# A change to a kernel

A Trainium2 kernel in raw Bass. Each change is traced through the code before it is run; then its result is given, and at the end why.

## The inputs

From the reference program:

~~~python
kernel_name = 'mk_seq_postln_d1_jaxref_r4_95c1f3'
~~~

The reference program's inputs, by name, type and shape:

~~~text
L0_attn_x: float32 [8, 1024, 256]
L0_attn_w_q: float32 [256, 256]
L0_attn_s_q: float32 []
L0_attn_b_q: float32 [256]
L0_attn_w_k: float32 [256, 256]
L0_attn_s_k: float32 []
L0_attn_b_k: float32 [256]
L0_attn_w_v: float32 [256, 256]
L0_attn_s_v: float32 []
L0_attn_b_v: float32 [256]
L0_attn_w_o: float32 [256, 256]
L0_attn_s_o: float32 []
L0_attn_b_o: float32 [256]
L0_ffn_w_gate: float32 [704, 256]
L0_ffn_w_up: float32 [704, 256]
L0_ffn_w_down: float32 [256, 704]
~~~

## The kernel

This version passes the check below. Parts that the changes do not touch are left out, as marked.

~~~python
import itertools
import math
from contextlib import ExitStack
from dataclasses import dataclass
from typing import Callable
import concourse.bass as bass
from concourse import mybir
F32 = mybir.dt.float32
F32R = mybir.dt.float32r
BF16 = mybir.dt.bfloat16
ALU = mybir.AluOpType
ACT = mybir.ActivationFunctionType
AX = mybir.AxisListType
P = 128
BANK = 512
NB, S, H = 8, 1024, 256
T = NB * S
NH, D = 16, 16
I = 704
BLK = 16
HC = H // P
GH = 4
NG = NH // GH
AV = 32
GP = GH // 2
HALF = P // 2
PARTS_Q = (0, 0, 1)
PARTS_K = (0, 1, 0)
SLOTS = len(PARTS_Q)
DV = D + 1
# ... lines 31 to 37 left out
PAIRS = 3
LOADS = 16 * 4 * SLOTS
NGR = NB * NG
READY = NGR - NG - 1
QH = S // BANK
# ... lines 43 to 55 left out
PRODUCTS = ((0, 0), (0, 1), (1, 0))
# ... lines 57 to 65 left out
class At:
    def __init__(self, r, k, unroll):
        self.r, self.k, self.u = r, k, unroll
    def plus(self, d):
        return At(self.r, self.k + d, self.u)
# ... lines 71 to 78 left out
    def ok(self, n):
        return self.r is not None or 0 <= self.k < n
# ... lines 81 to 89 left out
def wait(eng, sem, n):
    if isinstance(n, int):
        if n > 0:
            eng.wait_ge(sem, n)
    else:
        assert n.min_val > 0
        eng.wait_ge(sem, n)
class Chain:
    def __init__(self, eng, sem, per_step, i):
        self.eng, self.sem, self.n, self.per, self.i = eng, sem, 0, per_step, i
# ... lines 100 to 107 left out
def max_column(u):
    half, pair, t = max_tile_at(u)
    return (half * GP + pair) * (S // P) + t
class MaximaOut:
    def __init__(self, turned_rows, mrow, turned, parted, arrived):
        self.turned_rows, self.mrow, self.turned, self.parted, self.arrived = turned_rows, mrow, turned, parted, arrived
    def turn(self, nc, dve, negmax, i):
        wait(dve, self.parted, i.lin(2))
        nc.vector.transpose(self.turned_rows[:, :], negmax[:, i.slot(RING)]).then_inc(self.turned, 1)
    def part(self, nc, pool, i):
        pool.wait_ge(self.turned, i.lin(1, 1))
        wait(pool, self.arrived, i.lin(ARRIVED))
        nc.gpsimd.tensor_copy(self.mrow[:, 0], self.turned_rows[:, :]).then_inc(self.parted, 1)
        pool.wait_ge(self.parted, i.lin(2, 1))
        nc.gpsimd.tensor_tensor(self.mrow[:, 1], self.turned_rows[:, :], self.mrow[:, 0].bitcast(F32),
                                ALU.subtract).then_inc(self.parted, 1)
    def into_stack(self, sp, qs, i):
        sp.wait_ge(self.parted, i.lin(2, 2))
        for part in range(2):
            rows = qs[KR + part:P:HALF, i.slot(RING)].bitcast(F32).rearrange("a j (t b q) -> a (j t) b q", b=P // BQ,
                                                                             q=BQ)
            for b in range(P // BQ):
                sp.dma_start(rows[:, :, b, :], self.mrow[b * BQ:(b + 1) * BQ, part].bitcast(F32)
                             ).then_inc(self.arrived, 16)
def build(nc, x, w_q, s_q, b_q, w_k, s_k, b_k, w_v, s_v, b_v, w_o, s_o, b_o, w_gate, w_up, w_down, out):
    x_tok = x.rearrange("b s h -> (b s) h")
    out_tok = out.rearrange("b s h -> (b s) h")
    qk_dram = nc.dram_tensor("qk_parts", [2, 2, NB, H, S], F32, kind="Internal").ap()
# ... lines 136 to 148 stand in the diff
        amax_w = sb("amax_w", [P, 3, 8 * H // BLK])
        rcp_w = sb("rcp_w", [P, 3, 8 * H // BLK])
        numbers = sb("numbers", [P, 5])
        qs = sb("qs", [P, RING, GP, S], F32R)
        ks = sb("ks", [P, RING, GP, S], F32R)
        stack_in = [sem(f"stack_in{j}") for j in range(RING)]
        negmax = sb("negmax", [P, RING, MU])
        halfmax = sb("halfmax", [P, 2, QH, MU])
        turned_rows = sb("turned_rows", [P, MU])
        mrow = sb("mrow", [P, 2, MU], F32R)
        craw = sb("craw", [P, QH, BANK])
        sums = sb("sums", [GH * SB, QH, BANK // SB])
        maxima_out = MaximaOut(turned_rows, mrow, sem("mrow_turned"), sem("mrow_parted"), sem("mrow_in"))
        qk_stored = [sem(f"qk_stored{j}") for j in range(2)]
        craw_ready = sem("craw_ready")
        craw_stored = [sem(f"craw_stored{j}") for j in range(QH)]
        rden_ready = sem("rden_ready")
        rden_stored = sem("rden_stored")
        pair_in = [sem(f"pair_in{j}") for j in range(PAIRS)]
        passing_stored = sem("passing_stored")
        weights_in = [sem(f"weights_in{j}") for j in range(4)]
        qk_consts_in = [sem(f"qk_consts_in{j}") for j in range(2)]
# ... lines 171 to 174 left out
        wt_psum = sem("wt_psum")
        wt_ready = sem("wt_ready")
        wt_split = sem("wt_split")
        scales_done = sem("scales_done")
        with ExitStack() as inner:
# ... lines 180 to 190 stand in the diff
        room = sb("room", [P, PR * GH * BANK])
# ... lines 192 to 205 stand in the diff
            def _(sp):
                first.sync(sp)
                second.sync(sp)
                third.sync(sp, range(TILES_RUN))
            @block.gpsimd
# ... lines 211 to 221 left out
                first.scalar(act)
                second.scalar(act)
                third.scalar(act, range(FILL, TILES_RUN))
            @block.vector
            def _(dve):
# ... lines 227 to 233 stand in the diff
    TJ = C // P
    MAX_FROM = S // C + 3
    MAX_PER = 4
    TURN = MAX_FROM + MU // MAX_PER
# ... lines 238 to 241 left out
    MX, QK, VV = 2, 4, 6
    w_nat = (vals[:, LAST:].rearrange("p t h d -> p (t h d)")[:, 0:4 * HC * H]
             .rearrange("p (m c h) -> p m c h", m=4, c=HC))
    xh = qs[:, 2].rearrange("p j n -> p (j n)").rearrange("p (s c n) -> p s c n", s=2, c=HC)
    wqk = sb("wqk", [P, 2, 2, HC, H], F32R)
    xin = sb("xin", [P, 2, TJ, H])
    wv = sb("wv", [P, 2, HC, H], F32R)
    xl = sb("xl", [P, 2, HC, C], F32R)
    qf = sb("qf", [P, 2, C])
    parts = sb("parts", [P, 2, 4, 2, C], F32R)
# ... lines 252 to 265 left out
    qk_split = sem("qk_split")
# ... lines 267 to 271 left out
    def w_bank(m):
        return (MX, MX + 1, VV, MX)[m]
# ... lines 274 to 297 left out
    def sync(sp):
        def load_weights(m):
            sp.dma_start(w_nat[:, m], ws[m].rearrange("(c p) i -> p c i", p=P)).then_inc(weights_in[m], 16)
# ... lines 301 to 315 left out
        def stage_weights(job):
# ... lines 317 to 322 left out
            dst = staged(job).rearrange("p (c i) -> p c i", c=src.shape[1])
            sp.dma_start(dst, src).then_inc(stage_in, 16)
        for i in chunks():
# ... lines 326 to 329 left out
            for m in range(4):
                sp.wait_ge(qk_split, i.lin(4, m + 1))
                half = qk_dram[m // 2].rearrange("t b (c p) n -> b c p t n", p=P)
                half = half[bass.ds(i.turn(2, 1), 1), m % 2, :, :, i.slot(2) * C:(i.slot(2) + 1) * C]
# ... lines 334 to 353 left out
        for half in range(2):
# ... lines 355 to 360 left out
    def tensor(pe):
        def weights_by_input(m):
# ... lines 363 to 365 left out
            for c in range(HC):
                for o in range(HC):
                    last = nc.tensor.transpose(ps[:, w_bank(m), c * H + o * P:c * H + (o + 1) * P],
                                               w_nat[:, m, o, c * P:(c + 1) * P], ident[:, :])
            last.then_inc(wT_psum, 1)
        def transpose_x(i):
            pe.wait_ge(x_in[i.slot(2)], i.turn(2, 16, 16))
            wait(pe, x_split, i.lin(1))
            for c in range(HC):
                for j in range(TJ):
                    last = nc.tensor.transpose(ps[:, c, j * P:(j + 1) * P],
                                               xin[:, i.slot(2), j, c * P:(c + 1) * P], ident[:, :])
            last.then_inc(xT_psum, 1)
        def max_unit(i, k):
# ... lines 380 to 382 left out
            group, t, pair, bank = unit_at(u)
            if u % MU == 0:
                pe.wait_ge(stack_in[group], LOADS)
            wait(pe, max_read, u)
            for half in range(2):
                rows = slice(half * HALF, half * HALF + KR)
                last = nc.tensor.matmul(ps[:, MX + half, :], qs[rows, group, pair, t * P:(t + 1) * P],
                                        ks[rows, group, pair, bank * BANK:(bank + 1) * BANK],
                                        start=True, stop=True)
            last.then_inc(max_psum, 1)
        def queries_and_keys(i, m):
            wait(pe, qk_float, i.lin(4, m - 1))
            for n, (a, b) in enumerate(PROJECTED):
# ... lines 396 to 398 left out
                for c in range(HC):
                    last = nc.tensor.matmul(ps[:, QK + m % 2, :], wqk[:, a, m // 2, c, (m % 2) * P:(m % 2 + 1) * P],
                                            x_half[:, i.slot(2), c, :], start=n == 0 and c == 0,
                                            stop=n == len(PROJECTED) - 1 and c == HC - 1)
            last.then_inc(qk_psum, 1)
        def values(i, j):
            if j % 2 == 0:
                wait(pe, v_ready, i.lin(2, j // 2 - 1))
            for n, (a, b) in enumerate(PRODUCTS):
                x_half = xl if a else xh
                for c in range(HC):
                    last = nc.tensor.matmul(ps[:, VV + j // 2, (j % 2) * H:(j % 2 + 1) * H],
                                            x_half[:, i.slot(2), c, j * P:(j + 1) * P], wv[:, b, c, :],
                                            start=n == 0 and c == 0, stop=n == len(PRODUCTS) - 1 and c == HC - 1)
            if j % 2 == 1:
                last.then_inc(v_psum, 1)
# ... lines 415 to 450 left out
    def scalar(act):
        def copy_x(i):
            act.wait_ge(xT_psum, i.lin(1, 1))
            if i.plus(2).ok(NCH):
                load_chunk(act, i.plus(2))
            wait(act, v_psum, i.lin(2, -2))
# ... lines 457 to 463 stand in the diff
            act.wait_ge(qk_psum, i.lin(4, m + 1))
            wait(act, qk_split, i.lin(4, m - 1))
            nc.scalar.activation(qf[:, m % 2], ps[:, QK + m % 2, :], ACT.Identity,
                                 bias=b_col[:, m // 2, m % 2:m % 2 + 1],
                                 scale=s_all[:, m // 2:m // 2 + 1])
            nc.scalar.activation(parts[:, i.slot(2), m, 0], ps[:, QK + m % 2, :], ACT.Identity,
                                 bias=b_col[:, m // 2, m % 2:m % 2 + 1],
                                 scale=s_all[:, m // 2:m // 2 + 1]).then_inc(qk_float, 1)
# ... lines 472 to 475 left out
        for i in chunks():
# ... lines 477 to 480 left out
            wait(act, qk_stored[i.slot(2)], i.turn(2, 64))
            if i.k == 0:
                act.wait_ge(qk_consts_in[0], 32)
            copy_qk(i, 0)
            copy_qk(i, 1)
            if i.k == 0:
                copy_x(i.plus(1))
                act.wait_ge(qk_consts_in[1], 32)
            copy_qk(i, 2)
            copy_qk(i, 3)
    def vector(dve):
        def take_max(i, k):
            u = units(i)[k]
            if u is not None:
                group, t, pair, bank = unit_at(u)
                dve.wait_ge(max_psum, u + 1)
                both = halfmax[:, group, bank].rearrange("p (a n) -> p a n", a=2)
                nc.vector.tensor_reduce(both[:, :, pair * (S // P) + t:pair * (S // P) + t + 1], ps[:, MX:MX + 2, :],
# ... lines 499 to 503 left out
            nc.vector.tensor_tensor(whole, first, second, ALU.min).then_inc(max_whole, 1)
        def split_x(i):
            dve.wait_ge(xh_ready, i.lin(1, 1))
            nc.vector.tensor_tensor(xl[:, i.slot(2)], ps[:, 0:2, :], xh[:, i.slot(2)].bitcast(F32),
# ... lines 508 to 514 stand in the diff
            p = parts[:, i.slot(2), m]
            dve.wait_ge(qk_float, i.lin(4, m + 1))
            nc.vector.tensor_tensor(p[:, 1], qf[:, m % 2], p[:, 0].bitcast(F32),
                                    ALU.subtract).then_inc(qk_split, 1)
        def weight_scales(which):
# ... lines 520 to 524 left out
            if piece < 2:
# ... lines 526 to 528 left out
                nc.vector.tensor_reduce(amax_w[0:np_, job, blocks], w[:, blocks], AX.X, ALU.max,
                                        apply_absolute_value=True).then_inc(scales_done, 1)
                return
            dve.wait_ge(scales_done, 4 * job + 2)
            nc.vector.tensor_scalar(amax_w[0:np_, job, 0:nb], amax_w[0:np_, job, 0:nb], 1.0 / 6.0, 1e-12,
                                    ALU.mult, ALU.max).then_inc(scales_done, 1)
            dve.wait_ge(scales_done, 4 * job + 3)
            nc.vector.reciprocal(rcp_w[0:np_, job, 0:nb], amax_w[0:np_, job, 0:nb]).then_inc(scales_done, 1)
        def values(i, n):
            dve.wait_ge(v_psum, i.lin(2, n + 1))
            for j in (2 * n, 2 * n + 1):
                last = nc.vector.scalar_tensor_tensor(
                    out=vals[:, i.k * TJ + j, :, 0:D],
                    in0=ps[:, VV + n, (j % 2) * H:(j % 2 + 1) * H].rearrange("p (h d) -> p h d", d=D),
                    scalar=s_all[:, 2:3], in1=b_row[:, 0].rearrange("p (h d) -> p h d", d=D),
                    op0=ALU.mult, op1=ALU.add)
            last.then_inc(v_ready, 1)
        split_weights(0)
        split_x(At(None, 0, 2))
        split_weights(1)
        split_weights(2)
        for i in chunks():
            if i.k == TURN:
# ... lines 552 to 557 stand in the diff
            take_max(i, 1)
            split_qk(i, 1)
            if i.k == 0:
                split_x(i.plus(1))
                dve.wait_ge(vo_consts_in, 64)
# ... lines 563 to 577 left out
def ffn_weight_jobs(wgu, wd):
    np_ = wgu.shape[0]
    return [(wgu[:, 0].rearrange("p j (n e) -> p (j n) e", e=BLK), np_, 8 * H // BLK),
            (wgu[:, 1].rearrange("p j (n e) -> p (j n) e", e=BLK), np_, 8 * H // BLK),
            (wd[:, :, :].rearrange("p c (n e) -> p (c n) e", e=BLK), P, HC * I // BLK)]
def invert_sums(nc, dve, i, sums, craw_stored, rden_ready):
    for qh in range(QH):
        dve.wait_ge(craw_stored[qh], i.lin(32, 32))
    nc.vector.reciprocal(sums[:, :, :], sums[:, :, :]).then_inc(rden_ready, 1)
def store_rden(sp, i, rden_dram, sums, rden_ready, rden_stored):
    sp.wait_ge(rden_ready, i.lin(1, 1))
    n = i.lin(1)
# ... lines 590 to 609 stand in the diff
    part = (PARTS_Q, PARTS_K)[side][j]
    for half in range(2):
        src = groups[part, bass.ds(i.lin(1), 1), half].rearrange("x d j n -> (x d) j n")
        at = half * HALF + j * D
        eng.dma_start(stack[at:at + D, n].bitcast(F32), src).then_inc(stack_in[n], 16)
def load_stacks(eng, i, qk_dram, qs, ks, stack_in):
    for side, stack in enumerate((qs, ks)):
        for j in range(len(PARTS_Q)):
# ... lines 618 to 624 stand in the diff
    SRING = 3
    MX, SC, PV = 0, 4, 7
    WB = I // 8
    FQ_PER_GROUP = 6
    FQ_STEPS = 6 * (2 * len(MIDS) + 5)
# ... lines 630 to 634 left out
    score_psum = sem("score_psum")
    prob_ready = sem("prob_ready")
    pv_done = sem("pv_done")
    fq_chain = sem("fq_chain")
    passing_in = sem("passing_in")
    passing_ready = sem("passing_ready")
# ... lines 641 to 644 left out
    BARE = (NGR - 1) * ST - AHEAD
    BARE_BANKS = (0, 2, 3, 4)
    WT = 5
# ... lines 648 to 668 left out
    def blocks():
        tile, quarter, last = 0, 0, GH * (BARE + 1)
# ... lines 671 to 718 left out
    def sync(sp):
        projections_done(sp)
        def store(i, qh):
            sp.wait_ge(craw_ready, i.lin(QH, qh + 1))
            n = i.lin(1)
            sp.dma_start(ctx_dram[bass.ds(n % NG, 1), :, bass.ds((n // NG) * S + qh * BANK, BANK)]
                         .rearrange("a p n -> (a p) n"), craw[:, qh]).then_inc(craw_stored[qh], 16)
            if qh == 0:
                wait(sp, rden_stored, i.lin(16 * QH))
            sp.dma_start(sums[:, qh], craw[D:P:AV, qh, :].rearrange("h (s n) -> h s n", s=SB)
                         ).then_inc(craw_stored[qh], 16)
        def load_passing(p):
            done = (p // (NG) + 1) * NG
# ... lines 732 to 743 stand in the diff
                load_stacks(sp, i.plus(2), qk_dram, qs, ks, stack_in)
            if i.k == 0:
                for j in range(2):
                    sp.dma_start(wgu[:, j], ffn_ws[j].rearrange("(j p) h -> p j h", p=WB)).then_inc(ffn_w_in[j], 16)
                sp.dma_start(wd[:, :, :], ffn_ws[2].rearrange("(c p) i -> p c i", p=P)).then_inc(ffn_w_in[2], 16)
            if i.plus(-1).ok(NGR):
                store_rden(sp, i.plus(-1), rden_dram, sums, rden_ready, rden_stored)
            if i.plus(-NG - 1).ok(READY):
                store_passing(i.k - NG - 1)
            if i.ok(NGR):
                store(i, 0)
            if i.plus(-NG).ok(READY):
                load_passing(i.k - NG)
# ... lines 757 to 765 stand in the diff
        def max_bank(i, u, bank):
            if u == 0 and bank == 0:
                pe.wait_ge(stack_in[i.slot(RING)], i.turn(RING, LOADS, LOADS))
            if max_number(i, u, bank) >= 4:
                pe.wait_ge(max_read, reads_done[max_number(i, u, bank) - 4])
            half, pair, t = max_tile_at(u)
            rows = slice(half * HALF, half * HALF + KR)
            nc.tensor.matmul(ps[:, MX + max_number(i, u, bank) % 4, :],
                             qs[rows, i.slot(RING), pair, t * P:(t + 1) * P],
                             ks[rows, i.slot(RING), pair, bank * BANK:(bank + 1) * BANK],
                             start=True, stop=True).then_inc(max_psum, 1)
        def score_tile(i, s, n):
# ... lines 778 to 780 left out
            wait(pe, prob_ready, i.lin(ST * GH, scores_due(i, s, n)))
            ended = number(i, s) // KT - 1
            if 0 <= ended < TURNS and number(i, s) * GH + n == turn_tile(ended):
                pe.wait_ge(craw_ready, ended + 1)
# ... lines 785 to 789 left out
            qh, kt = divmod(s, KT)
            pair, half = divmod(score_order(i, s)[n], 2)
# ... lines 792 to 803 left out
        def values(step, quarters):
            i, s = step_at(step)
            qh, kt = divmod(s, KT)
            cols = slice(quarters.start * QUARTER, quarters.stop * QUARTER)
            if quarters.start == 0:
                pe.wait_ge(prob_ready, i.lin(ST * GH, (s + 1) * GH))
                if kt == 0 and row(i, s) > 0:
                    if row(i, s) <= TURNS:
                        pe.wait_ge(prob_ready, turn_tile(row(i, s) - 1) - SRING + 1)
                    else:
                        wait(pe, craw_ready, i.lin(QH, qh))
                if i.k == 0 and s == 0:
                    pe.wait_ge(v_ready, 2 * (T // BANK))
            for h in range(GH):
                last = nc.tensor.matmul(ps[h * AV:h * AV + DV, value_banks[row(i, s)], cols],
# ... lines 819 to 821 left out
            if quarters.stop == GH:
                last.then_inc(pv_done, 1)
        def weights_across(n):
# ... lines 825 to 830 left out
            if piece == 0:
                wait(pe, wt_split, u)
            for j in range(4 * piece, 4 * piece + 4):
                last = nc.tensor.transpose(ps[:, WT + j // 4, (j % 4) * WB:(j % 4 + 1) * WB],
                                           wgu[:, m, j, c * P:(c + 1) * P], ident[0:WB, 0:WB])
            if piece == PIECES - 1:
                last.then_inc(wt_psum, 1)
# ... lines 838 to 855 left out
        for half in range(2):
            values(NGR * ST - 1, range(2 * half, 2 * half + 2))
    def scalar(act):
# ... lines 859 to 869 left out
        for i in groups():
            for s in range(ST):
                j, t = (i.plus(1), 0) if s == ST - 1 else (i, s + 1)
                before, qh = (i, s // KT - 1) if s else (i.plus(-1), QH - 1)
# ... lines 874 to 886 left out
    def vector(dve):
        def take_max(i, u, halves):
            column, at = max_column(u), MX + max_number(i, u, 0) % 4
            if len(halves) > 1:
                dve.wait_ge(max_psum, max_number(i, u, QH - 1) + 1)
# ... lines 892 to 898 left out
        def whole_max(i):
# ... lines 900 to 902 left out
            dve.wait_ge(max_read, reads_done[max_number(i, MU - 1, QH - 1)])
            nc.vector.tensor_tensor(whole, first, second, ALU.min).then_inc(max_whole, 1)
        def weights_across(u):
# ... lines 906 to 908 left out
            high, low = (wguT[:, part, c, m * I:(m + 1) * I].rearrange("p (b n) -> p b n", b=2)
                         for part in range(2))
            nc.vector.tensor_copy(high, across).then_inc(wt_ready, 1)
            dve.wait_ge(wt_ready, u + 1)
            nc.vector.tensor_tensor(low, across, high.bitcast(F32), ALU.subtract).then_inc(wt_split, 1)
# ... lines 914 to 935 left out
    def gpsimd(pool):
# ... lines 937 to 944 left out
        def pass_pair(p):
            pool.wait_ge(passing_in, 80 * (p + 1))
            nc.gpsimd.tensor_tensor(passing[:, 0], passing[:, 0], passing[:, 2],
                                    ALU.mult).then_inc(passing_ready, 1)
# ... lines 949 to 954 stand in the diff
            nc.gpsimd.tensor_tensor(sums[:, :, :], sums[:, :, :],
                                    numbers[:, 4:5].unsqueeze(2).to_broadcast([P, QH, BANK // SB]),
                                    ALU.pow).then_inc(rden_ready, 1)
        def next_maxima():
            if group[0] >= 2:
                invert(At(None, group[0] - 2, RING))
            maxima_out.part(nc, pool, At(None, group[0], RING))
            group[0] += 1
            if 0 <= group[0] - 2 - NG < READY:
# ... lines 964 to 966 left out
        pool.wait_ge(scales_done, 12)
        for job in range(3):
            pool.wait_ge(ffn_w_in[job], 16)
        for job, half in itertools.product(range(3), range(2)):
# ... lines 971 to 975 left out
            rcp = rcp_w[0:np_, job, blocks].unsqueeze(2).to_broadcast([np_, nb, BLK])
# ... lines 977 to 980 left out
            for m, (mid, gain) in enumerate(MIDS):
                dst = mag if m == 0 else tmp
# ... lines 983 to 993 left out
def feed_buffers(sb):
    IC = (I + P - 1) // P
# ... lines 996 to 1006 left out
    hg = sb("hg", [P, I])
    hq = sb("hq", [P, I])
    hT = sb("hT", [P, IC, P])
    fin = sb("fin", [P, 2, H])
# ... lines 1011 to 1017 stand in the diff
    U = 7
    NBX, NBH = H // BLK, I // BLK
    RDEN_IN, RDEN_OUT = 6, 8
    RAW = 2 * READY
    def takes(room):
        taken = [0]
        def take(*shape):
            at = taken[0]
            taken[0] = at + math.prod(shape)
            part = room[:, at:taken[0]]
            return part if len(shape) == 1 else part.rearrange("p (a b) -> p a b", a=shape[0])
# ... lines 1029 to 1047 left out
    sems = {name: sem(name) for name in names}
# ... lines 1049 to 1051 left out
    def due(eng, name, n):
        wait(eng, sems[name], min(n, NT) if isinstance(n, int) else n)
    def each(ks):
        return (At(None, k, U) for k in ks)
    def sync(sp, ks):
        def load(t):
            p = t.k // 2
# ... lines 1059 to 1080 stand in the diff
                    due(sp, "fin_ready", t.lin(1, 1))
                else:
                    sp.wait_ge(sems["last_ready"], 1)
                sp.dma_start(out_tok[bass.ds(t.lin(P), P), :], fin[:, t.slot(2)]
                             ).then_inc(stored[t.slot(2)], 16)
        for j in range(2):
            sp.wait_ge(stored[j], 16 * (NT // 2))
    def part_of(t, c):
        return slice(0, P) if c < IC - 1 else slice(t.slot(2) * HALF, (t.slot(2) + 1) * HALF)
    def across(t, c):
        if c < IC - 1:
            return slice(0, P), slice(c * P, (c + 1) * P)
        return slice(0, part_of(t, c).stop), slice(I - part_of(t, c).stop, I)
    def tensor(pe, ks, cs=range(HC)):
        def output_projection(t):
            pair, half = t.k // 2, t.k % 2
            if 0 in cs:
                if t.k < RAW:
                    pe.wait_ge(pair_in[pair % PAIRS], pair_loads(pair))
# ... lines 1100 to 1108 stand in the diff
            due(pe, "xqT_ready", t.lin(1, 1))
            due(pe, "h_made", t.lin(1))
            for n0 in range(0, 2 * I, BANK):
                n1 = min(n0 + BANK, 2 * I)
                for n, (a, b) in enumerate(PRODUCTS):
                    for c in range(HC):
                        last = nc.tensor.matmul(ps[:, GU + n0 // BANK, 0:n1 - n0], xqT[:, a, c, :],
                                                wguT[:, b, c, n0:n1], start=n == 0 and c == 0,
                                                stop=n == len(PRODUCTS) - 1 and c == HC - 1)
                if n0 < I <= n1:
                    last.then_inc(sems["gate_psum"], 1)
            last.then_inc(sems["up_psum"], 1)
        def h_by_width(t):
            due(pe, "hq_ready", t.lin(1, 1))
            for c in (4, 5, 0, 1, 2, 3):
                rows, columns = across(t, c)
                last = nc.tensor.transpose(ps[rows, HT + c // 4, (c % 4) * P:(c % 4 + 1) * P],
                                           hq[:, columns], ident[:, :])
                if c in (3, IC - 1):
                    last.then_inc(sems["hT_psum"], 1)
        def wd_across(n):
            pe.wait_ge(wt_ready, 2 * HC + n)
            for c in (2 * n, 2 * n + 1):
                for tile in range(1 if c < IC - 1 else 2):
                    rows, columns = across(At(None, tile, U), c)
                    if tile == 1:
                        pe.wait_ge(craw_ready, QH * NGR)
                    for o in range(HC):
                        last = nc.tensor.transpose(
                            ps[rows, DN[tile], (c % 2) * H + o * P:(c % 2) * H + (o + 1) * P],
                            wd[:, o, columns], ident[:, :])
            last.then_inc(wt_psum, 1)
        def down(t):
# ... lines 1142 to 1144 left out
            for c in (4, 0, 1, 2, 3):
                if c in (4, 0):
                    pe.wait_ge(sems["hT_ready"], t.lin(2, 1 if c == 4 else 2))
                last = nc.tensor.matmul(ps[:, DN[t.slot(2)], 0:H], hT[:, c, :], wdT[:, c, :],
                                        start=c == 4, stop=False)
            last.then_inc(sems["dn_read"], 1)
# ... lines 1151 to 1156 left out
        def x1_by_width(t):
            due(pe, "xq_ready", t.lin(1, 1))
            due(pe, "xqT_ready", t.lin(1))
            wait(pe, sems["hT_ready"], min(t.lin(2, 1 - 2 * 3), 2 * NT))
            for c in range(HC):
                last = nc.tensor.transpose(x_across[:, c * P:(c + 1) * P], xq[:, c * P:(c + 1) * P],
                                           ident[:, :])
            last.then_inc(sems["xt_psum"], 1)
# ... lines 1165 to 1172 left out
    def scalar(act, ks, lags=range(10)):
# ... lines 1174 to 1178 left out
        def output(t):
# ... lines 1180 to 1183 left out
            wait(act, stored[t.slot(2)], t.turn(2, 16))
# ... lines 1185 to 1217 left out
        def bend_h(t):
# ... lines 1219 to 1224 left out
            nc.scalar.activation(hm[:, n], bend_of_h[:, :], ACT.Identity,
                                 bias=numbers[:, 3:4]).then_inc(sems["hm_ready"], 1)
        def copy_wd(n):
            act.wait_ge(wt_psum, 2 * HC + n + 1)
            whole = min(2, IC - 1 - 2 * n)
            last = nc.scalar.activation(wdT[:, 2 * n:2 * n + whole, :],
                                        ps[:, DN[0], 0:whole * H].rearrange("p (c o) -> p c o", o=H), ACT.Copy)
            for tile in range(0 if whole == 2 else 2):
                rows = part_of(At(None, tile, U), IC - 1)
                last = nc.scalar.activation(wdT[rows, IC - 1, :], ps[rows, DN[tile], H:2 * H], ACT.Copy)
            last.then_inc(wt_ready, 1)
        def copy_xqT(t):
            due(act, "xt_psum", t.lin(1, 1))
            due(act, "up_psum", t.lin(1))
            nc.scalar.activation(xqT[:, 0].rearrange("p c n -> p (c n)"), x_across,
                                 ACT.Copy).then_inc(sems["xqT_high"], 1)
# ... lines 1241 to 1247 left out
    def vector(dve, ks):
# ... lines 1249 to 1276 left out
        for i in each(ks):
# ... lines 1278 to 1292 left out
            if on1:
                due(dve, "wo_psum", t1.lin(1, 1))
                pair, half = t1.k // 2, t1.k % 2
                if t1.k < RAW:
                    dve.wait_ge(pair_in[pair % PAIRS], pair_loads(pair))
                else:
# ... lines 1299 to 1305 stand in the diff
                nc.vector.tensor_tensor(xqT[:, 1].rearrange("p c n -> p (c n)"), x_across,
                                        xqT[:, 0].rearrange("p c n -> p (c n)").bitcast(F32),
                                        ALU.subtract).then_inc(sems["xqT_ready"], 1)
            if on2 or on4:
                which = slice(0 if on4 else NBH, NBH + NBX if on2 else NBH)
# ... lines 1311 to 1323 left out
            if on2:
# ... lines 1325 to 1327 left out
                nc.vector.tensor_tensor(xg[:, :], xn[:, :], xm[:, :],
                                        ALU.subtract).then_inc(sems["xgrid_ready"], 1)
# ... lines 1330 to 1338 left out
            if t4.k == NT - 1:
                due(dve, "hsum_ready", t4.lin(1, 1))
                due(dve, "hq_ready", t4.lin(1))
                nc.vector.tensor_tensor(hg[:, :], hn[:, n4], hm[:, n4], ALU.subtract).then_inc(sems["hgrid_ready"], 1)
                due(dve, "hgrid_ready", t4.lin(1, 1))
                wait(dve, sems["hT_psum"], t4.lin(2))
                nc.vector.tensor_tensor(by(hq[:, :]), by(hg[:, :]), hs[:, n4, 1].unsqueeze(2).to_broadcast([P, NBH, BLK]),
                                        ALU.mult).then_inc(sems["hq_ready"], 1)
            if on3:
# ... lines 1348 to 1350 left out
                nc.vector.tensor_tensor(h[:, :], sg[:, :], up, ALU.mult).then_inc(sems["h_made"], 1)
# ... lines 1352 to 1355 left out
            if t7.k == NT - 1:
                due(dve, "rstd2_ready", t7.lin(1, 1))
                wait(dve, stored[t7.slot(2)], t7.turn(2, 16))
                nc.vector.tensor_scalar(fin[:, t7.slot(2)], z[:, t7.slot(2)], mv[:, second(t7), 0:1],
                                        rstd[:, second(t7), 1:2], ALU.subtract, ALU.mult).then_inc(sems["last_ready"], 1)
    def gpsimd(pool, ks):
        def power(t, n, chain, name):
            link = Chain(pool, sems[chain], 1, t)
            link(nc.gpsimd.tensor_tensor(rstd[:, n, 0:1], mv[:, n, 1:2], numbers[:, 0:1], ALU.add))
            nc.gpsimd.tensor_tensor(rstd[:, n, 1:2], rstd[:, n, 0:1], numbers[:, 1:2],
                                    ALU.pow).then_inc(sems[name], 1)
            link.close()
        for i in each(ks):
# ... lines 1369 to 1377 stand in the diff
                due(pool, "mv1_ready", t.lin(1, 1))
                due(pool, "x1_ready", t.lin(1))
                power(t, 0, "pow1_chain", "rstd1_ready")
            t = i.plus(-2)
            if t.ok(NT):
                due(pool, "xgrid_ready", t.lin(1, 1))
                due(pool, "xt_psum", t.lin(1))
                nc.gpsimd.tensor_tensor(xq[:, :].rearrange("p (n e) -> p n e", e=BLK),
                                        xg[:, :].rearrange("p (n e) -> p n e", e=BLK),
                                        xs[:, t.slot(2), 1].unsqueeze(2).to_broadcast([P, NBX, BLK]),
                                        ALU.mult).then_inc(sems["xq_ready"], 1)
            t = i.plus(-4)
            if t.ok(NT - 1):
                due(pool, "hsum_ready", t.lin(1, 1))
                nc.gpsimd.tensor_tensor(hg[:, :], hn[:, t.slot(2)], hm[:, t.slot(2)],
                                        ALU.subtract).then_inc(sems["hgrid_ready"], 1)
                due(pool, "hgrid_ready", t.lin(1, 1))
                wait(pool, sems["hT_psum"], t.lin(2))
                nc.gpsimd.tensor_tensor(hq[:, :].rearrange("p (n e) -> p n e", e=BLK),
                                        hg[:, :].rearrange("p (n e) -> p n e", e=BLK),
                                        hs[:, t.slot(2), 1].unsqueeze(2).to_broadcast([P, NBH, BLK]),
                                        ALU.mult).then_inc(sems["hq_ready"], 1)
# ... lines 1400 to 1424 left out
~~~

## The check

Each version is built for the chip and then run in the instruction-level simulator with its race detector on. The run must end, and the outputs must be finite and agree with the reference within bounds. A version can fail by a data race, a semaphore race, a deadlock, NaN or inf, wrong values, a read of memory that it has not written, or a refusal by the build. The simulator fills memory that was never written with NaN and refuses most reads of bytes that still belong to an earlier tile.

## Change 1, to the kernel above

~~~diff
--- before.py
+++ after.py
@@ -136,13 +136,15 @@
     ctx_dram = nc.dram_tensor("ctx_raw", [NG, P, T], F32, kind="Internal").ap()
     rden_dram = nc.dram_tensor("rden", [NH, T], F32, kind="Internal").ap()
     ready_dram = nc.dram_tensor("ready", [READY, P, 2 * HC * 2 * P], F32, kind="Internal").ap()
+    plus_dram = nc.dram_tensor("plus_ready", [READY, P, HC * 2 * P], F32, kind="Internal").ap()
     with ExitStack() as ctx:
         sb = lambda name, shape, dt=F32: ctx.enter_context(nc.sbuf_tensor(name, shape, dt))
         sem = lambda name: ctx.enter_context(nc.semaphore(name))
         local = lambda inner: lambda name, shape, dt=F32: inner.enter_context(nc.sbuf_tensor(name, shape, dt))
         ps = ctx.enter_context(nc.psum_tensor("ps", [P, 8, BANK], F32))
         ident = sb("ident", [P, P])
-        wT = sb("wT", [P, 2, HC, H])
+        wT = sb("wT", [P, HC, H])
+        wo_half = sb("wo_half", [P, 2, HC, H], F32R)
         s_all = sb("s_all", [P, 4])
         b_col = sb("b_col", [P, 2, HC])
         b_row = sb("b_row", [P, 2, H])
@@ -180,11 +182,12 @@
             sbi = local(inner)
             vals = sbi("vals", [P, NTILES, NH, DV])
             first = project(nc, sbi, sem, x_tok, (w_q, w_k, w_v, w_o), (s_q, s_k, s_v, s_o), (b_q, b_k, b_v, b_o),
-                            (w_gate, w_up, w_down), amax_w, rcp_w, scales_done, qk_dram, vals, ps, ident, wT, s_all, b_col, b_row, numbers, weights_in, qk_consts_in,
+                            (w_gate, w_up, w_down), amax_w, rcp_w, scales_done, qk_dram, vals, ps, ident, wT, wo_half, s_all, b_col, b_row, numbers, weights_in, qk_consts_in,
                             vo_consts_in, qs, ks, stack_in, negmax, halfmax, maxima_out, qk_stored, qk_float,
                             v_ready)
         passing = sb("passing", [P, 3, HC, 2 * P])
-        pairs = sb("pairs", [P, PAIRS, 3, HC, 2 * P])
+        pairs = sb("pairs", [P, PAIRS, 2, HC, 2 * P], F32R)
+        plus = sb("plus", [P, PAIRS, 2, H])
         wguT = sb("wguT", [P, 2, HC, 2 * I], F32R)
         wdT = sb("wdT", [P, (I + P - 1) // P, H])
         buffers = feed_buffers(sb)
@@ -192,14 +195,18 @@
         fq = sb("fq", [P, 3 * 4 * H])
         wd = sb("wd", [P, HC, I])
         spare = sb("spare", [P, 1])
+        passing_half = sb("passing_half", [P, 2, HC, 2 * P], F32R)
+        late = sb("late", [P, 2, HC, 2 * P])
+        raws = ((passing[:, 0], passing[:, 2]), (late[:, 0], late[:, 1]))
+        raw_in = [sem(f"raw_in{j}") for j in range(2)]
         third = feed(nc, sem, room, fq, buffers, x_tok, ctx_dram, rden_dram, out_tok, ps, ident, wT, s_all, b_row,
                      wguT, wd, wdT, wt_psum, wt_ready, wt_split, numbers, sums, craw_ready, craw_stored, rden_ready, rden_stored,
-                     ready_dram, pairs, pair_in, passing_stored)
+                     ready_dram, plus_dram, pairs, plus, raws, raw_in, pair_in, passing_stored, wo_half)
         with ExitStack() as inner:
             second = attend(nc, local(inner), sem, room, qk_dram, vals, ctx_dram, rden_dram, ps, ident,
                             (w_gate, w_up, w_down), amax_w, rcp_w, scales_done, ffn_w_in, wguT, wdT, qs, ks, stack_in,
                             negmax, halfmax, maxima_out, qk_stored, qk_float, v_ready, wt_ready, wt_split, craw, sums,
-                            craw_ready, craw_stored, rden_ready, rden_stored, x_tok, ready_dram, passing, pairs, pair_in, passing_stored, b_row,
+                            craw_ready, craw_stored, rden_ready, rden_stored, x_tok, ready_dram, plus_dram, passing, passing_half, pairs, plus, pair_in, passing_stored, b_row,
                             [fq[:, j * 4 * H:(j + 1) * 4 * H] for j in range(3)], wd, wt_psum, numbers, spare, third)
         with nc.Block() as block:
             @block.sync
@@ -227,7 +234,7 @@
                 first.vector(dve)
                 second.vector(dve)
                 third.vector(dve, range(FILL, TILES_RUN))
-def project(nc, sb, sem, x_tok, ws, ss, bs, ffn_ws, amax_w, rcp_w, scales_done, qk_dram, vals, ps, ident, wT, s_all, b_col, b_row, numbers, weights_in,
+def project(nc, sb, sem, x_tok, ws, ss, bs, ffn_ws, amax_w, rcp_w, scales_done, qk_dram, vals, ps, ident, wT, wo_half, s_all, b_col, b_row, numbers, weights_in,
             qk_consts_in, vo_consts_in, qs, ks, stack_in, negmax, halfmax, maxima_out, qk_stored, qk_float, v_ready):
     C = BANK
     NCH = T // C
@@ -457,7 +464,9 @@
             nc.scalar.activation(xh[:, i.slot(2)], ps[:, 0:2, :], ACT.Copy).then_inc(xh_ready, 1)
         def copy_weights(m):
             act.wait_ge(wT_psum, m + 1)
-            dst = (wqk[:, 0, 0], wqk[:, 0, 1], wv[:, 0], wT[:, 1])[m]
+            if m == 3:
+                nc.scalar.activation(wT[:, :, :], ps[:, w_bank(m), :].rearrange("p (c o) -> p c o", c=HC), ACT.Copy)
+            dst = (wqk[:, 0, 0], wqk[:, 0, 1], wv[:, 0], wo_half[:, 0])[m]
             nc.scalar.activation(dst, ps[:, w_bank(m), :].rearrange("p (c o) -> p c o", c=HC),
                                  ACT.Copy).then_inc(wT_ready, 1)
         def copy_qk(i, m):
@@ -508,7 +517,7 @@
                                     ALU.subtract).then_inc(x_split, 1)
         def split_weights(m):
             dve.wait_ge(wT_ready, m + 1)
-            high, low = (wqk[:, part, m] if m < 2 else wv[:, part] for part in range(2))
+            high, low = (wqk[:, part, m] if m < 2 else (wv, wo_half)[m - 2][:, part] for part in range(2))
             nc.vector.tensor_tensor(low, ps[:, w_bank(m), :].rearrange("p (c o) -> p c o", c=HC),
                                     high.bitcast(F32), ALU.subtract).then_inc(w_split, 1)
         def split_qk(i, m):
@@ -552,6 +561,8 @@
                 dve.wait_ge(max_whole, 1)
                 maxima_out.turn(nc, dve, negmax, At(None, 0, RING))
             take_max(i, 0)
+            if i.k == 1:
+                split_weights(3)
             if 0 < i.k < NCH - 1:
                 split_x(i.plus(1))
             split_qk(i, 0)
@@ -590,20 +601,22 @@
     for qh in range(QH):
         dst = rden_dram[bass.ds((n % NG) * GH, GH), bass.ds((n // NG) * S + qh * BANK, BANK)]
         sp.dma_start(dst.rearrange("h (s n) -> h s n", s=SB), sums[:, qh]).then_inc(rden_stored, 16)
-def load_raw(sp, p, x_tok, ctx_dram, rden_dram, dst, loaded):
+def load_raw(sp, p, ctx_dram, rden_dram, raw_to, rden_to, loaded):
     raw = ctx_dram.rearrange("(c g) (h a) t -> c (g h) a t", c=HC, a=AV)[:, :, 0:D, :]
     rden = rden_dram.rearrange("(c h) t -> c h t", c=HC)
     tokens = bass.ds(p * 2 * P, 2 * P)
     for c in range(HC):
-        sp.dma_start(dst[:, 0, c], raw[c, :, :, tokens]).then_inc(loaded, 16)
-        sp.dma_start(dst[:, 2, c], rden[c, :, tokens].unsqueeze(1).to_broadcast([NH // HC, D, 2 * P])
+        sp.dma_start(raw_to[:, c], raw[c, :, :, tokens]).then_inc(loaded, 16)
+        sp.dma_start(rden_to[:, c], rden[c, :, tokens].unsqueeze(1).to_broadcast([NH // HC, D, 2 * P])
                      ).then_inc(loaded, 16)
-    sp.dma_start(dst[:, 1], x_tok[tokens, :].rearrange("(j p) h -> p j h", p=P)).then_inc(loaded, 16)
-def load_ready(sp, p, ready_dram, pairs, pair_in):
-    sp.dma_start(pairs[:, p % PAIRS, 0:2], ready_dram[p].rearrange("p (a c n) -> p a c n", a=2, c=HC)
+def load_x(sp, p, x_tok, dst, loaded):
+    sp.dma_start(dst, x_tok[bass.ds(p * 2 * P, 2 * P), :].rearrange("(j p) h -> p j h", p=P)).then_inc(loaded, 16)
+def load_ready(sp, p, ready_dram, plus_dram, pairs, plus, pair_in):
+    sp.dma_start(pairs[:, p % PAIRS].bitcast(F32), ready_dram[p].rearrange("p (a c n) -> p a c n", a=2, c=HC)
                  ).then_inc(pair_in[p % PAIRS], 16)
+    sp.dma_start(plus[:, p % PAIRS], plus_dram[p].rearrange("p (j h) -> p j h", j=2)).then_inc(pair_in[p % PAIRS], 16)
 def pair_loads(p):
-    return sum(16 if q < READY else 80 for q in range(p % PAIRS, p + 1, PAIRS))
+    return sum(32 if q < READY else 16 for q in range(p % PAIRS, p + 1, PAIRS))
 def load_stack(eng, i, side, j, qk_dram, stack, stack_in):
     n = i.slot(RING)
     groups = qk_dram[side].rearrange("t b (g j a d) n -> t (b g) a d j n", d=D, a=2, j=GP)
@@ -618,7 +631,7 @@
             load_stack(eng, i, side, j, qk_dram, stack, stack_in)
 def attend(nc, sb, sem, room, qk_dram, vals, ctx_dram, rden_dram, ps, ident, ffn_ws, amax_w, rcp_w,
            scales_done, ffn_w_in, wguT, wdT, qs, ks, stack_in, negmax, halfmax, maxima_out, qk_stored, qk_float, v_ready, wt_ready, wt_split, craw, sums,
-           craw_ready, craw_stored, rden_ready, rden_stored, x_tok, ready_dram, passing, pairs, pair_in, passing_stored, b_row, fq, wd,
+           craw_ready, craw_stored, rden_ready, rden_stored, x_tok, ready_dram, plus_dram, passing, passing_half, pairs, plus, pair_in, passing_stored, b_row, fq, wd,
            wt_psum, numbers, spare, fill):
     KT = S // P
     ST = QH * KT
@@ -732,12 +745,14 @@
             for qh in range(QH):
                 sp.wait_ge(craw_stored[qh], 32 * done)
             sp.wait_ge(rden_stored, 16 * QH * done)
-            wait(sp, passing_stored, 16 * p)
-            load_raw(sp, p, x_tok, ctx_dram, rden_dram, passing, passing_in)
+            wait(sp, passing_stored, 32 * p)
+            load_raw(sp, p, ctx_dram, rden_dram, passing[:, 0], passing[:, 2], passing_in)
+            load_x(sp, p, x_tok, passing[:, 1], passing_in)
         def store_passing(p):
-            sp.wait_ge(passing_ready, 2 * (p + 1))
-            sp.dma_start(ready_dram[p].rearrange("p (a c n) -> p a c n", a=2, c=HC), passing[:, 0:2]
+            sp.wait_ge(passing_ready, 4 * (p + 1))
+            sp.dma_start(ready_dram[p].rearrange("p (a c n) -> p a c n", a=2, c=HC), passing_half[:, :].bitcast(F32)
                          ).then_inc(passing_stored, 16)
+            sp.dma_start(plus_dram[p].rearrange("p (j h) -> p j h", j=2), passing[:, 1]).then_inc(passing_stored, 16)
         for i in groups():
             if i.ok(NGR - 2):
                 wait(sp, pv_done, i.lin(ST))
@@ -757,9 +772,9 @@
             if i.ok(NGR - 1):
                 maxima_out.into_stack(sp, qs, i.plus(1))
             if i.k == NGR - 3:
-                sp.wait_ge(passing_stored, 16 * PAIRS)
+                sp.wait_ge(passing_stored, 32 * PAIRS)
                 for p in range(PAIRS):
-                    load_ready(sp, p, ready_dram, pairs, pair_in)
+                    load_ready(sp, p, ready_dram, plus_dram, pairs, plus, pair_in)
             if i.ok(NGR):
                 store(i, 1)
     def tensor(pe):
@@ -949,6 +964,12 @@
             for j in range(2):
                 last = nc.gpsimd.tensor_tensor(passing[:, 1, j], passing[:, 1, j], b_row[:, 1], ALU.add)
             last.then_inc(passing_ready, 1)
+            pool.wait_ge(passing_ready, 4 * p + 1)
+            wait(pool, passing_stored, 32 * p)
+            nc.gpsimd.tensor_copy(passing_half[:, 0], passing[:, 0]).then_inc(passing_ready, 1)
+            pool.wait_ge(passing_ready, 4 * p + 3)
+            nc.gpsimd.tensor_tensor(passing_half[:, 1], passing[:, 0], passing_half[:, 0].bitcast(F32),
+                                    ALU.subtract).then_inc(passing_ready, 1)
         def invert(i):
             for qh in range(QH):
                 pool.wait_ge(craw_stored[qh], i.lin(32, 32))
@@ -1011,7 +1032,7 @@
     return stats, mv, rstd, centre, bend_of_x, bend_of_h, xm, xqT, blocks, hm, hg, hq, hT, fin
 def feed(nc, sem, room, first_room, buffers, x_tok, ctx_dram, rden_dram, out_tok, ps, ident, wT, s_all, b_row, wguT, wd, wdT,
          wt_psum, wt_ready, wt_split, numbers, sums, craw_ready, craw_stored, rden_ready, rden_stored,
-         ready_dram, pairs, pair_in, passing_stored):
+         ready_dram, plus_dram, pairs, plus, raws, raw_in, pair_in, passing_stored, wo_half):
     NT = T // P
     IC = (I + P - 1) // P
     DN, WO, HT, GU = (0, 7), 1, 2, 4
@@ -1059,22 +1080,29 @@
             due(sp, "wo_used", t.lin(1, 2 - 2 * PAIRS))
             if p < READY:
                 if p == PAIRS:
-                    sp.wait_ge(passing_stored, 16 * (READY - 1))
+                    sp.wait_ge(passing_stored, 32 * (READY - 1))
                 if p == READY - 1:
-                    sp.wait_ge(passing_stored, 16 * READY)
-                load_ready(sp, p, ready_dram, pairs, pair_in)
+                    sp.wait_ge(passing_stored, 32 * READY)
+                load_ready(sp, p, ready_dram, plus_dram, pairs, plus, pair_in)
             else:
-                if p == READY:
-                    for qh in range(QH):
-                        sp.wait_ge(craw_stored[qh], 32 * NGR)
-                    sp.wait_ge(rden_stored, 16 * QH * NGR)
-                load_raw(sp, p, x_tok, ctx_dram, rden_dram, pairs[:, p % PAIRS], pair_in[p % PAIRS])
+                load_x(sp, p, x_tok, plus[:, p % PAIRS], pair_in[p % PAIRS])
+        def load_late(p):
+            if p == READY:
+                sp.wait_ge(passing_stored, 32 * READY)
+                for qh in range(QH):
+                    sp.wait_ge(craw_stored[qh], 32 * NGR)
+                sp.wait_ge(rden_stored, 16 * QH * NGR)
+            if p >= READY + 2:
+                sp.wait_ge(sems["wo_psum"], 2 * p - 2)
+            load_raw(sp, p, ctx_dram, rden_dram, *raws[p % 2], raw_in[p % 2])
         for i in each(ks):
             if i.k == RDEN_OUT:
                 store_rden(sp, At(None, NGR - 1, U), rden_dram, sums, rden_ready, rden_stored)
             t = i.plus(2 * (PAIRS - 1))
             if i.k % 2 == 0 and i.k > 0 and t.ok(NT):
                 load(t)
+            if i.k % 2 == 0 and READY <= i.k // 2 + 1 and i.plus(2).ok(NT):
+                load_late(i.k // 2 + 1)
             t = i.plus(-9)
             if t.ok(NT):
                 if t.k < NT - 1:
@@ -1100,9 +1128,15 @@
                 else:
                     pe.wait_ge(sems["ctx_ready"], t.k - RAW + 1)
                 due(pe, "wo_used", t.lin(1))
+            tokens = slice(half * P, (half + 1) * P)
             for c in cs:
-                last = nc.tensor.matmul(ps[:, WO, 0:H], pairs[:, pair % PAIRS, 0, c, half * P:(half + 1) * P], wT[:, 1, c, :],
-                                        start=c == 0, stop=c == HC - 1)
+                if t.k >= RAW:
+                    last = nc.tensor.matmul(ps[:, WO, 0:H], raws[pair % 2][0][:, c, tokens], wT[:, c, :],
+                                            start=c == 0, stop=c == HC - 1)
+                    continue
+                for n, (a, b) in enumerate(PRODUCTS):
+                    last = nc.tensor.matmul(ps[:, WO, 0:H], pairs[:, pair % PAIRS, a, c, tokens], wo_half[:, b, c, :],
+                                            start=n == 0 and c == 0, stop=n == len(PRODUCTS) - 1 and c == HC - 1)
             if HC - 1 in cs:
                 last.then_inc(sems["wo_psum"], 1)
         def gate_and_up(t):
@@ -1299,7 +1333,7 @@
                     dve.wait_ge(sems["xb_ready"], t1.k - RAW + 1)
                 due(dve, "x1_ready", t1.lin(1))
                 nc.vector.scalar_tensor_tensor(out=y[:, :], in0=ps[:, WO, 0:H], scalar=s_all[:, 3:4],
-                                               in1=pairs[:, pair % PAIRS, 1, half], op0=ALU.mult,
+                                               in1=plus[:, pair % PAIRS, half], op0=ALU.mult,
                                                op1=ALU.add).then_inc(sems["wo_used"], 1)
             if on3:
                 due(dve, "xqT_high", t3.lin(1, 1))
@@ -1369,9 +1403,10 @@
             if RAW <= i.k < NT:
                 pair, half = i.k // 2, i.k % 2
                 pool.wait_ge(pair_in[pair % PAIRS], pair_loads(pair))
-                raw, rcp = (pairs[:, pair % PAIRS, part, :, half * P:(half + 1) * P] for part in (0, 2))
+                pool.wait_ge(raw_in[pair % 2], 64 * ((pair - READY) // 2 + 1))
+                raw, rcp = (part[:, :, half * P:(half + 1) * P] for part in raws[pair % 2])
                 nc.gpsimd.tensor_tensor(raw, raw, rcp, ALU.mult).then_inc(sems["ctx_ready"], 1)
-                with_b = pairs[:, pair % PAIRS, 1, half]
+                with_b = plus[:, pair % PAIRS, half]
                 nc.gpsimd.tensor_tensor(with_b, with_b, b_row[:, 1], ALU.add).then_inc(sems["xb_ready"], 1)
             t = i.plus(-1)
             if t.ok(NT):
~~~

### Trace

1. The diff, in order.
- New DRAM `plus_dram`; `wT` shrinks to [P,HC,H]; new `wo_half` [P,2,HC,H] F32R.
- `pairs` goes from 3 planes to 2 as F32R; new `plus`; new `passing_half`, `late`, `raws`, `raw_in[0..1]`.
- `copy_weights(3)` writes both `wT` and `wo_half[:,0]`; `split_weights(3)` is added on the vector queue at chunk 1, reading PSUM bank 2.
- `load_raw` is split from `load_x`; `load_ready` issues two DMAs; `pair_loads` counts 32 or 16.
- `passing_stored` counts 32 per pair; `passing_ready` counts 4 per pair; `pass_pair` gains a copy and a subtract.
- Feed: `load`, `load_late`, `output_projection`, the vector residual read, and the pool's late multiply and bias add.

2. Constants. NG = 4, NGR = 32, READY = 27, NT = 64, RAW = 54, PAIRS = 3. Token pairs are 0..31, and 27..31 are late.

3. Space. `wT` plus `wo_half` is 2048+4096 against 4096, so +2048 B per partition. `pairs` was 3·3·2·256·4 = 18432; now 12288 plus 6144 for `plus`, so 0. `passing_half` and `late` add 4096 each. Growth is 10240 B. `PR` and several buffers are left out, so the total cannot be formed; some risk stays.

4. Does memory released by the first `inner` stack clash with the new names? `vals` belongs to the closed stack but is read in attention, so later tensors may lie over its consumed batches. In allocation order `pairs`+`plus` fill exactly the old 18432 B, and `wguT` keeps its offset relative to `vals`. `plus`, like `pairs`, is first loaded at group 29. `passing_half` and `late` come after `spare`. Before them lie 53248 B up to `wdT`, then `hg`, `hq`, `hT`, `fin` (10752 B), then `fq` 12288 and `wd` 5632, already above the 69632 B of `vals`. They can only meet projection scratch. The pool writes `passing_half` after `passing_in`, whose loads SP issues after `projections_done(sp)`. That closes it as far as the printed lines show.

5. `split_weights(3)`. It waits `wT_ready >= 4`, subtracts `wo_half[:,0]` from `ps[:, 2]` and writes `wo_half[:,1]`: one PSUM input, one SBUF input, legal for VectorE. Both ScalarE writes precede the increment on a FIFO engine. Could PE overwrite bank 2 first? `max_unit` begins at chunk MAX_FROM = 2+3 = 5. `transpose_x` waits `x_split`, and the vector queue reaches its third `x_split` increment (`split_x` of chunk 2) only after this split. PE's transposes for later chunks need higher counts, so bank 2 is read before the first maximum. The same chain orders `wo_half` and `wT` before their PE reads.

6. Can that wait hang? If ScalarE reached `copy_weights(3)` only after `copy_qk(1, 2)`, which waits `qk_split >= 5`, the vector queue would be stuck before its fifth split. The call's position is in left-out lines, so no cycle is shown. `take_max` at chunk 1 does not touch bank 2.

7. `pass_pair`. Multiply gives 4p+1, bias add 4p+2, copy 4p+3, subtract 4p+4. The copy waits 4p+1, the subtract 4p+3, the store 4(p+1). For p=0: 1, 3, 4; for p=26: 105, 107, 108. All increments come from one engine in program order. The copy also waits `passing_stored` 32p, so the previous store has finished reading `passing_half`. A cycle? SP stores p-1 and loads p in the same group p+4, and the load itself already waits 32p. No cycle. `passing_in` is still 4·16+16 = 80.

8. `passing_stored`. Two DMAs of 16 share it, but store p needs `passing_ready` 4(p+1), whose copy waited 32p; stores never overlap those of the previous pair. Hence waits 96 (group 29), 832 and 864 are each met only by complete stores. Shapes: `passing_half` gives 2·2·256 = 1024, matching `ready_dram`; `passing[:,1]` gives 512, matching `plus_dram`.

9. `pair_loads`. Pair 0: 32. Pair 26 (slot 2: 2,5,...,26, nine loads): 288. Pair 27 (slot 0: nine ready plus one late): 304. Pair 30: 320. Pair 31: slot 1 has nine ready (288) plus 28 and 31, 320. `load` waits `wo_used >= 2p-4`, both tiles of pair p-3, protecting both `pairs` and `plus`.

10. `output_projection`. With `cs` = (0,1): c=0,n=0 has start, c=1,n=2 has stop. With `cs` split into c=0 then c=1, start appears only in the first call and stop in the last. Six F32R products write WO; the low-low term is dropped as in the other split products. Late tiles pair F32 `raws` with F32 `wT`. The PE wait on `wo_used` still precedes the writes.

11. `load_late`. i.k = 52,54,56,58,60 give p = 27,28,29,30,31. Pair 27 goes to `late`, 28 to `passing` planes 0 and 2. At p=27 SP waits 864, so every pool and DMA use of `passing` has ended, then the final `craw_stored` and `rden_stored`. p=29 waits `wo_psum >= 56`: tiles 54 and 55 read `late`. p=31 waits 60: tiles 58 and 59. `raw_in` targets: 27→64, 29→128, 31→192 on slot 1; 28→64, 30→128 on slot 0; each load is four DMAs, 64.

12. Does SP hang there? At i.k=56 the existing load of tile 60 already waits `wo_used >= 56`, stronger than `wo_psum >= 56`. At i.k=58 both are 58. At i.k=60 only tile 59 is needed; its pair 29 was loaded at i.k=56. Output stores lag nine tiles and keep the same distance. Pool at tile 58 waits for pair 29, whose load needs only tile 55. Progress holds.

13. Late pool work: `part[:, :, half]` is [P,2,128] for both operands, all SBUF, legal for GpSimd. PE waits `ctx_ready`, vector waits `xb_ready` before reading `plus`. Pool reads of a slot precede PE's `wo_psum`, so the refill is ordered after them too.

14. Weighing. No fault is met in the printed lines. The open points are the unseen space total and the unseen place of `copy_weights(3)`. The riskiest new access is the refill of `raws` for pairs 29 to 31, closed by `sp.wait_ge(sems["wo_psum"], 2 * p - 2)`. The forecast is that it passes.

Verdict before the run: it passes the check (chance of passing: 83 in 100).

### Result

The version passed the check. It also gave the right result on a Trainium2 chip.

## Why change 1 passed

A near version failed with a data race:

~~~text
RaceCondition: Single-core race (core 0)
WRITE(room) without proper synchronization with prior op READ(parts) that updates qk_stored0 to 464, but this WRITE only waited on qk_stored0 >= 448. The prior op is SDMA packets on HWDGE queue of SP (qSPDynamicHW) engines 0,1,2,3,4,5,6,7,8,9,10,11,12,13,14,15 (#97 on engine 0).
Prior Instruction I-215 :  SP DMACopy wait:S[qk_split]>=57 out=[dt.float32@qk_parts_set+1835008:[[1024, 128], [2097152, 2], [1, 512]]] in=[dt.float32@parts_set:[[8192, 128], [512, 2], [1, 512]]] queue=qSPDynamicHW mode=Copy oob_is_err=True cce_op=AluOpType.bypass single_packet=False ant_dge_precooked=True  update:S[qk_stored0]+=16
[cut]
~~~

From that version to this one (the hunks that bear on the fault; 3 others are left out):

~~~diff
--- before.py
+++ after.py
@@ -187,10 +187,6 @@
                             v_ready)
         passing = sb("passing", [P, 3, HC, 2 * P])
-        passing_half = sb("passing_half", [P, 2, HC, 2 * P], F32R)
         pairs = sb("pairs", [P, PAIRS, 2, HC, 2 * P], F32R)
         plus = sb("plus", [P, PAIRS, 2, H])
-        late = sb("late", [P, 2, HC, 2 * P])
-        raws = ((passing[:, 0], passing[:, 2]), (late[:, 0], late[:, 1]))
-        raw_in = sem("raw_in")
         wguT = sb("wguT", [P, 2, HC, 2 * I], F32R)
         wdT = sb("wdT", [P, (I + P - 1) // P, H])
@@ -200,4 +196,8 @@
         wd = sb("wd", [P, HC, I])
         spare = sb("spare", [P, 1])
+        passing_half = sb("passing_half", [P, 2, HC, 2 * P], F32R)
+        late = sb("late", [P, 2, HC, 2 * P])
+        raws = ((passing[:, 0], passing[:, 2]), (late[:, 0], late[:, 1]))
+        raw_in = [sem(f"raw_in{j}") for j in range(2)]
         third = feed(nc, sem, room, fq, buffers, x_tok, ctx_dram, rden_dram, out_tok, ps, ident, wT, s_all, b_row,
                      wguT, wd, wdT, wt_psum, wt_ready, wt_split, numbers, sums, craw_ready, craw_stored, rden_ready, rden_stored,
~~~

The easiest thing to break was the overlay of later buffers on projection scratch. `parts` lives in the first inner stack. `room` is allocated after that stack closes, so it can occupy the same bytes.

This version turns the old 18432 B `pairs` into 12288 B of `pairs` plus 6144 B of `plus`. It declares `passing_half` and `late` after `spare`, so everything before `room` keeps its total size. The 2048 B added by `wT` and `wo_half` come before both stacks and move both sides equally.

The near version declared `passing_half` and `late` (4096 B each) before `wguT`, which put `room` 8192 B further on. Its message reports WRITE(room) against READ(parts). The read is chunk 14's first store: `qk_split` 57 = 4·14+1, bringing `qk_stored0` to 464. The write had waited only for 448 = 7·64, the stores through chunk 12. The writing instruction is cut off, so which writer it was is not known. The code supplies the layout and the message supplies the rule: an overlaid write must be ordered after the last DMA read of the old bytes, which this write's wait for 448 did not do.

Two other points of this version guard against separate hazards, neither named by the message. The wait on `4 * p + 1` orders the pool copy after the multiply; the near version's lines for it are not printed. `raw_in[p % 2]` keeps one pair's increments from filling another's count, a hazard the Trainium skill describes for DMAs sharing a semaphore.

The trace in hindsight. The forecast was right. Step 4 came closest to the deciding fact: `pairs` and `plus` fill exactly the old 18432 B and the new buffers come after `spare`. It tested this for `vals`, `wguT` and `passing_half`. It never set `room` against `parts`, the pair that raced in the near version, and step 14 named a different access as the riskiest. Steps 7 and 11 correctly recount the `4p+1` wait and the per-slot `raw_in` targets.



Steps 3 and 6 left open the space total and the place of `copy_weights(3)`, both in left-out lines. The passing build and run show that the space fits and that no deadlock occurs. Step 4's safety of the overlays also leaned on unprinted sizes and waits.

To carry over. When new buffers are added to a kernel whose later allocations reuse a closed stack's bytes, check each later buffer's offset, not only the new ones: declaring a buffer earlier can slide an unchanged one onto bytes whose last DMA read its waits do not cover.
